# A change to a kernel

A Trainium2 kernel in raw Bass. Each change is traced through the code before it is run; then its result is given, and at the end why.

## The inputs

The reference program's inputs, by name, type and shape:

~~~text
x: float32 [6250, 256]
src: int32 [200000]
dst: int32 [200000]
L0_gnn_w1: float32 [256, 256]
L0_gnn_b1: float32 [256]
L0_gnn_g1: float32 [256]
L0_gnn_bt1: float32 [256]
L0_gnn_wg: float32 [512, 512]
L0_gnn_bg: float32 [512]
L0_gnn_gg: float32 [512]
L0_gnn_btg: float32 [512]
L0_gnn_w2: float32 [256, 512]
L0_gnn_b2: float32 [256]
L0_gnn_g2: float32 [256]
L0_gnn_bt2: float32 [256]
L0_ffn_Wr: float32 [256, 8]
L0_ffn_br: float32 [8]
L0_ffn_W1: float32 [8, 256, 256]
L0_ffn_b1: float32 [8, 256]
L0_ffn_g1: float32 [8, 256]
L0_ffn_be1: float32 [8, 256]
L0_ffn_m1: float32 [8, 256]
L0_ffn_v1: float32 [8, 256]
L0_ffn_W2: float32 [8, 256, 256]
L0_ffn_b2: float32 [8, 256]
L0_ffn_g2: float32 [8, 256]
L0_ffn_be2: float32 [8, 256]
L0_ffn_m2: float32 [8, 256]
L0_ffn_v2: float32 [8, 256]
L0_ffn_Wo: float32 [8, 256, 256]
L0_ffn_bo: float32 [8, 256]
~~~

## The kernel

This version passes the check below. Parts that the changes do not touch are left out, as marked.

~~~python
from contextlib import ExitStack
import numpy as np
import concourse.bass as bass
from concourse import mybir
F32 = mybir.dt.float32
F32R = mybir.dt.float32r
BF16 = mybir.dt.bfloat16
I32 = mybir.dt.int32
ALU = mybir.AluOpType
ACT = mybir.ActivationFunctionType
AXX = mybir.AxisListType.X
P = 128
N = 6250
C = 256
KC = C // P
E = 200000
NE = 8
NT = -(-N // P)
TPC = 7
NCH = NT // TPC
CW = TPC * P
NP = NT * P
TAIL = N - (NT - 1) * P
CUT = 512
PIECES = ((0, CUT), (CUT, CW - CUT))
# ... lines 26 to 37 left out
EPS = 1e-5
# ... lines 39 to 48 left out
        at, out = self.base, {}
# ... lines 50 to 54 left out
    def at(self, name, shape, dtype, offset):
        return self.nc.alloc_sbuf_tensor_at(name, shape, dtype, offset=offset)
def build(nc, io):
    ctx = ExitStack()
    with ctx:
        plan = Plan(nc)
        def sem(name):
            return ctx.enter_context(nc.semaphore(name))
        gates = {}
        def wait(eng, s, value):
            eng.wait_ge(s, value)
            if not isinstance(value, int):
                eng.sem_inc(gates[eng.engine], 1)
        for e, nm in ((nc.tensor, "pe"), (nc.vector, "dve"), (nc.scalar, "act"), (nc.gpsimd, "pool"), (nc.sync, "sp")):
            gates[e.engine] = sem("gate_" + nm)
        ztab = nc.dram_tensor("ztab", (NP, C), F32, kind="Internal").ap()
        res_d = nc.dram_tensor("res_d", (NP, C), F32, kind="Internal").ap()
# ... lines 72 to 76 left out
        ident = plan.at("ident", [P, P], F32, common["ident"])
        vecs = plan.at("vecs", [P, 512], F32, common["vecs"])
# ... lines 79 to 82 left out
        def sub(base, *names_sizes):
            at, out = base, {}
            for name, size in names_sizes:
                out[name] = at
                at += -(-size // 64) * 64
                assert at <= plan.top, (name, at, plan.top)
            return out
        off = {}
# ... lines 91 to 95 left out
        def vec(name, j=None):
            a, k = off[name]
            return vecs[:, a:a + k] if j is None else vecs[:, a + j:a + j + 1]
# ... lines 99 to 106 left out
        def dv(name, j=None):
            a, k = der[name]
            return vecs[:, a:a + k] if j is None else vecs[:, a + j:a + j + 1]
# ... lines 110 to 112 left out
        ps = ctx.enter_context(nc.psum_tensor("ps", [P, 8, 512], F32))
        def banks(b, n):
            return ps[:, b:b + n, :].rearrange("p b n -> p (b n)")
        def newton(dve, var, eps, sd, rs, t):
            dve.reciprocal(rs, sd)
            dve.drain()
            dve.tensor_tensor(t, rs, rs, ALU.mult)
            dve.drain()
            dve.scalar_tensor_tensor(out=t, in0=var, scalar=eps, in1=t, op0=ALU.add, op1=ALU.mult)
            dve.drain()
            dve.tensor_scalar(t, t, -0.5, 1.5, ALU.mult, ALU.add)
            dve.drain()
            dve.tensor_tensor(rs, rs, t, ALU.mult)
            dve.drain()
        def three(pe, out, pairs, first, last):
            n = len(pairs)
            for i, ((wh, wl), (xh, xl)) in enumerate(pairs):
                pe.matmul(out, wh, xh, start=first and i == 0, stop=False)
                pe.matmul(out, wh, xl, start=False, stop=False)
                r = pe.matmul(out, wl, xh, start=False, stop=last and i == n - 1)
# ... lines 133 to 138 stand in the diff
            eng.dma_start(tile[112:P - 1, :], full[112:P - 1, :]).then_inc(s, 16)
            eng.dma_start(tile[P - 1:P, 0:LASTW], dram[(P - 1) * WIN:E].rearrange("(a w) -> a w", a=1)).then_inc(s, 16)
        def tile_of(arr, c, t):
            return arr[:, bass.ds(c * TPC + t, 1), :].rearrange("p a n -> p (a n)")
        def layer_stats(dve, arr, c, s_done):
            for t in range(TPC):
                dve.bn_stats(st1[:, t, :], tile_of(arr, c, t))
            dve.drain()
            for t in range(TPC):
                dve.bn_aggr(mv1[:, t, :], st1[:, t, :])
            dve.drain()
            dve.sem_inc(s_done, 1)
        def layer_apply(dve, out, arr, c):
            for t in range(TPC):
                r = dve.tensor_scalar(out[:, t, :], tile_of(arr, c, t), mv1[:, t, 0:1], rs1[:, t:t + 1], ALU.subtract, ALU.mult)
            return r
# ... lines 155 to 179 left out
        s_x, s_xt, s_vec, s_w1, s_dst = sem("s_x"), sem("s_xt"), sem("s_vec"), sem("s_w1"), sem("s_dst")
        s_zero, s_idn, s_wh, s_wl, s_sgn = sem("s_zero"), sem("s_idn"), sem("s_wh"), sem("s_wl"), sem("s_sgn")
        s_mv, s_sd, s_h0, s_T, s_hi, s_lo = sem("s_mv"), sem("s_sd"), sem("s_h0"), sem("s_T"), sem("s_hi"), sem("s_lo")
        s_Z, s_zc, s_TT, s_tab, s_zst, s_zcopy = sem("s_Z"), sem("s_zc"), sem("s_TT"), sem("s_tab"), sem("s_zst"), sem("s_zcopy")
        s_xr, s_tfree, s_store = sem("s_xr"), sem("s_tfree"), sem("s_store")
        s_bnd, s_src = sem("s_bnd"), sem("s_src")
        s_bnv, s_bsd = sem("s_bnv"), sem("s_bsd")
        mv1 = fine[:, 0:14].rearrange("p (t n) -> p t n", n=2)
        sd1, rs1, t1 = fine[:, 14:21], fine[:, 21:28], fine[:, 28:35]
        st1 = fine[:, 40:82].rearrange("p (t n) -> p t n", n=6)
        bmv = fine[:, 90:98].rearrange("p (t n) -> p t n", n=2)
        bsd, brs, bt = fine[:, 100:104], fine[:, 104:108], fine[:, 108:112]
        def bn_vectors(dve, blocks, gamma, beta, a, c, s_var, s_sqrt, nth):
# ... lines 193 to 195 left out
            dve.sem_inc(s_var, 1)
# ... lines 197 to 204 left out
        def bn_sqrt(act, blocks, s_var, s_sqrt, nth):
            act.wait_ge(s_var, nth)
            act.activation(bsd[:, 0:blocks], bmv[:, 0:blocks, 1], ACT.Sqrt, bias=dv("eps")).then_inc(s_sqrt, 1)
        def rows(dram, c, last):
            return dram[bass.ds(c * CW, CW), :].rearrange("(t p) n -> p t n", p=P)
        with nc.Block() as block:
            @block.sync
            def _(sp):
                sp.dma_start(vecs[:, 0:nvec], io["vecs"]).then_inc(s_vec, 16)
                sp.dma_start(w1r[:], io["w1T"]).then_inc(s_w1, 16)
                def load(c):
                    sp.dma_start(x_all[:, bass.ds(c * TPC, TPC), :], rows(io["x"], c, False)).then_inc(s_x, 16)
                def store(c, last):
                    wait(sp, s_xr, c + 1)
                    sp.dma_start(rows(res_d, c, last), x_all[:, bass.ds(c * TPC, TPC), :]).then_inc(s_store, 16)
                    wait(sp, s_tab, c + 2)
                    sp.dma_start(rows(ztab, c, last), tabc[:]).then_inc(s_store, 16)
                    if not last:
                        sp.dma_start(rows(runs, c, last), tabc[:]).then_inc(s_store, 16)
                    else:
# ... lines 225 to 227 left out
                        sp.dma_start(runs[N - TAIL:N, :], tabc[0:TAIL, TPC - 1, :]).then_inc(s_store, 16)
                    wait(sp, s_store, 48 * c + (64 if last else 48))
                    sp.sem_inc(s_tfree, 1)
# ... lines 231 to 241 left out
                sp.dma_start(x_all[:, (c + 2) * TPC:NT - 1, :],
                             io["x"][a:a + (TPC - 1) * P, :].rearrange("(t p) n -> p t n", p=P)).then_inc(s_x, 16)
                sp.dma_start(x_all[0:TAIL, NT - 1, :], io["x"][N - TAIL:N, :]).then_inc(s_xt, 16)
# ... lines 245 to 248 left out
            def _(pool):
# ... lines 250 to 256 left out
                def body(c, last):
                    xs = x_all[:, bass.ds(c * TPC, TPC), :]
                    wait(pool, s_h0, c + 1)
                    pool.tensor_tensor(xs, xs, h0c[:], ALU.add).then_inc(s_xr, 1)
# ... lines 261 to 263 left out
            def _(act):
                act.sem_inc(s_tab, 1)
                act.wait_ge(s_w1, 16)
                act.activation(w1h[:], w1r[:], ACT.Copy).then_inc(s_wh, 1)
                act.wait_ge(s_sgn, 1)
                def root(c):
                    wait(act, s_mv, c + 1)
                    act.activation(sd1, mv1[:, :, 1], ACT.Sqrt, bias=dv("eps")).then_inc(s_sd, 1)
                def hi(c):
                    wait(act, s_T, c + 1)
                    act.activation(h0h[:], psk(), ACT.Copy).then_inc(s_hi, 1)
                def z_out(c):
                    wait(act, s_zst, c + 1)
                    for m in range(KC):
                        wait(act, s_Z, 2 * c + m + 1)
                        act.activation(zc[:, m, :], banks(4 + 2 * m, 2)[:, 0:CW], ACT.Identity,
                                       bias=dv("sb1", m), scale=dv("sgn", m)).then_inc(s_zc, 1)
                def keep(c):
# ... lines 282 to 285 left out
                    act.activation(tabc[:].rearrange("p t n -> p (t n)"), banks(4, 4)[:, 0:TPC * C], ACT.Copy).then_inc(s_tab, 1)
# ... lines 287 to 300 left out
            def _(dve):
                dve.memset(x_all[96:P, NT - 1, :], 0.0).then_inc(s_zero, 1)
                dve.sem_inc(s_tfree, 1)
                dve.sem_inc(s_zst, 1)
# ... lines 305 to 314 left out
                dve.sem_inc(s_sgn, 1)
                dve.wait_ge(s_wh, 1)
                dve.tensor_tensor(w1l[:], w1r[:], w1h[:].bitcast(F32), ALU.subtract).then_inc(s_wl, 1)
                def norm(c, last=False):
                    wait(dve, s_x, 16 * c + 16)
                    if last:
                        dve.wait_ge(s_xt, 16)
                    layer_stats(dve, x_all, c, s_mv)
                    wait(dve, s_sd, c + 1)
                    newton(dve, mv1[:, :, 1], EPS, sd1, rs1, t1)
                    if not (isinstance(c, int) and c == 0):
                        wait(dve, s_xr, c)
                    layer_apply(dve, h0c, x_all, c).then_inc(s_h0, 1)
                def low(c):
                    wait(dve, s_hi, c + 1)
                    dve.tensor_tensor(h0l[:], psk(), h0h[:].bitcast(F32), ALU.subtract).then_inc(s_lo, 1)
# ... lines 331 to 350 left out
            def _(pe):
# ... lines 352 to 424 left out
        with nc.Block() as block:
            @block.gpsimd
            def _(pool):
# ... lines 428 to 449 left out
            def _(act):
# ... lines 451 to 475 left out
            def _(sp):
# ... lines 477 to 493 left out
            def _(dve):
# ... lines 495 to 558 left out
            def _(pe):
# ... lines 560 to 569 left out
                with pe.Fori(0, NHALF) as j:
                    wait(pe, s_hl, j + 1)
                    for m in range(GM):
                        wait(pe, s_aev, GM * j + m + 1)
                        cols = slice(m * P, (m + 1) * P)
# ... lines 575 to 578 left out
        with nc.Block() as block:
            @block.vector
            def _(dve):
# ... lines 582 to 648 left out
            def _(pe):
# ... lines 650 to 661 left out
            def _(pool):
                pool.wait_ge(s_c3, 1)
                pool.indirect_dma_start(fix[:], None, runs, bass.IndirectOffsetOnAxis(ap=fixi[:], axis=0)).then_inc(s_fg, 16)
                pool.wait_ge(s_p2d, 1)
                pool.indirect_dma_start(runs, bass.IndirectOffsetOnAxis(ap=fixi[:], axis=0), fix[:], None).then_inc(s_fx, 16)
# ... lines 667 to 675 left out
        s_wb, s_wbh, s_wbl, s_px = sem("s_wb"), sem("s_wbh"), sem("s_wbl"), sem("s_px")
        s_gm = [sem(f"s_gm{t}") for t in range(TPC)]
        s_T3, s_md, s_mh, s_ml, s_G, s_gev = (sem("s3_" + k) for k in "T md mh ml G gev".split())
# ... lines 679 to 685 left out
        with nc.Block() as block:
            @block.sync
            def _(sp):
                sp.dma_start(wbr[:], io["wgT"][:, KC:2 * KC, :]).then_inc(s_wb, 16)
                sp.wait_ge(s_wb, 16)
            @block.gpsimd
            def _(pool):
                def body(c, last):
                    wait(pool, s_px, c + 1)
                    for t in range(TPC):
                        pool.indirect_dma_start(gm[:, t, :], None, runs,
                                                bass.IndirectOffsetOnAxis(ap=pos_stage[:, t:t + 1], axis=0)).then_inc(s_gm[t], 16)
                chunks(pool, body)
            @block.scalar
            def _(act):
                act.activation(pos_stage[:], pos_i[:, 0:TPC], ACT.Copy).then_inc(s_px, 1)
                act.wait_ge(s_wb, 16)
                act.activation(wbh[:], wbr[:], ACT.Copy).then_inc(s_wbh, 1)
                def step(c, par, first, last):
                    wait(act, s_T3, c + 1)
                    if not last:
                        act.activation(pos_stage[:], pos_i[:, bass.ds(c * TPC + TPC, TPC)], ACT.Copy).then_inc(s_px, 1)
                    wait(act, s_md, c + 1)
                    act.activation(mh[:, par, :, :], psk(), ACT.Copy).then_inc(s_mh, 1)
# ... lines 710 to 712 left out
            def _(dve):
                dve.sem_inc(s_gev, 2)
                dve.wait_ge(s_wbh, 1)
                dve.tensor_tensor(wbl[:], wbr[:], wbh[:].bitcast(F32), ALU.subtract).then_inc(s_wbl, 1)
# ... lines 717 to 722 left out
                def low(c, par):
                    wait(dve, s_mh, c + 1)
                    dve.tensor_tensor(ml[:, par, :, :], psk(), mh[:, par, :, :].bitcast(F32), ALU.subtract).then_inc(s_ml, 1)
                def g_out(c, m):
                    wait(dve, s_G, GM * c + m + 1)
                    gs = gT[:, m, bass.ds(c * CW, CW)]
                    dve.tensor_tensor(gs, banks(4 + 2 * (m % 2), 2)[:, 0:CW], gs, ALU.add).then_inc(s_gev, 1)
# ... lines 730 to 733 left out
                def step(c, par, first, last):
                    g_out(c, 0)
                    g_out(c, 1)
                    if not last:
                        diff(c + 1)
                    g_out(c, 2)
                    if not last:
                        low(c + 1, 1 - par)
                    g_out(c, 3)
                    dve.drain()
                    for m in range(GM):
                        stats(c, m, last)
# ... lines 746 to 751 left out
            def _(pe):
# ... lines 753 to 758 left out
                def step(c, par, first, last):
                    wait(pe, s_ml, c + 1)
                    for m in range(GM):
                        wait(pe, s_gev, GM * c + m + 1)
                        cols = slice(m * P, (m + 1) * P)
                        for b, (a, w) in enumerate(PIECES):
                            r = three(pe, ps[:, 4 + 2 * (m % 2) + b, 0:w],
                                      [((wbh[:, k, cols], wbl[:, k, cols]), (mh[:, par, k, a:a + w], ml[:, par, k, a:a + w]))
                                       for k in range(KC)], True, True)
                        r.then_inc(s_G, 1)
                        if m == 1 and not last:
                            turn(c + 1)
# ... lines 771 to 776 left out
        oT = plan.at("oT", [P, KC, NP], F32, q["oT"])
# ... lines 778 to 783 left out
        s_w2, s_w2h, s_w2l, s_u, s_uh, s_ul, s_O, s_oev = (sem("s4_" + k) for k in "w2 w2h w2l u uh ul O oev".split())
        with nc.Block() as block:
            @block.sync
            def _(sp):
                sp.dma_start(w2r[:], io["w2T"]).then_inc(s_w2, 16)
                sp.wait_ge(s_w2, 16)
            @block.scalar
            def _(act):
                act.wait_ge(s_w2, 16)
                act.activation(w2h[:], w2r[:], ACT.Copy).then_inc(s_w2h, 1)
                def body(c, last):
                    for j in range(2):
                        wait(act, s_ul, 2 * c + j + 1)
                        for k in range(GM):
                            r = act.activation(u[:, j, k, :], gT[:, k, bass.ds(c * CW + j * HW, HW)], ACT.Gelu_apprx_tanh,
                                               bias=dv("cg", k), scale=dv("ag", k))
                        r.then_inc(s_u, 1)
                        act.drain()
                        wait(act, s_O, 2 * c + j + 1)
                        act.activation(uh[:, j, :, :], u[:, j, :, :], ACT.Copy).then_inc(s_uh, 1)
# ... lines 804 to 806 left out
            def _(dve):
                dve.sem_inc(s_ul, 2)
                dve.sem_inc(s_oev, 2)
                dve.wait_ge(s_w2h, 1)
                dve.tensor_tensor(w2l[:], w2r[:], w2h[:].bitcast(F32), ALU.subtract).then_inc(s_w2l, 1)
                dve.wait_ge(s_w2l, 1)
                def low(n, j):
                    wait(dve, s_uh, n + 1)
                    dve.tensor_tensor(ul[:, j, :, :], u[:, j, :, :], uh[:, j, :, :].bitcast(F32), ALU.subtract).then_inc(s_ul, 1)
# ... lines 816 to 818 left out
                        r = dve.tensor_scalar(oT[:, m, bass.ds(n * HW, HW)], ps[:, 2 * j + m, 0:HW], vec("b2", m), None, ALU.add)
# ... lines 820 to 837 left out
            def _(pe):
                pe.sem_inc(s_O, 2)
                pe.wait_ge(s_w2l, 1)
                def body(c, last):
                    for j in range(2):
                        wait(pe, s_ul, 2 * c + j + 3)
                        wait(pe, s_oev, 2 * c + j + 1)
                        for m in range(KC):
                            cols = slice(m * P, (m + 1) * P)
                            r = three(pe, ps[:, 2 * j + m, 0:HW],
                                      [((w2h[:, k, cols], w2l[:, k, cols]), (uh[:, j, k, :], ul[:, j, k, :]))
                                       for k in range(GM)], True, True)
                        r.then_inc(s_O, 1)
                chunks(pe, body)
        q = sub(free0, ("oT", MAT), ("hnl", MAT), ("y", NT * C * 4), ("wv", NT * NE * 4),
                ("wraw", 3 * KC * C * 4), ("wh", 3 * KC * C * 4), ("wl", 3 * KC * C * 4), ("bufs", 0))
# ... lines 854 to 919 stand in the diff
                for l, (sc, bi) in enumerate((("fs1", "fc1"), ("fs2", "fc2"))):
                    i = str(l + 1)
                    dve.tensor_tensor(dv(sc), dv("fve")[:, 16 * l:16 * l + 16], vec("fg" + i), ALU.mult)
                    dve.tensor_tensor(dv(bi), vec("fb" + i), vec("fm" + i), ALU.subtract)
                    dve.drain()
# ... lines 925 to 1008 stand in the diff
        h1h = plan.at("h1h", [P, KC, CW], F32R, b["h1h"])
        h1l = plan.at("h1l", [P, KC, CW], F32R, b["h1l"])
        h2h = plan.at("h2h", [P, KC, CW], F32R, b["h2h"])
        h2l = plan.at("h2l", [P, KC, CW], F32R, b["h2l"])
        s_mm, s_ev, s_hl_, s_acc, s_l3b, s_wsh, s_wsl, s_ld, s_out, s_outx = (
            sem("s6_" + k) for k in "mm ev hl acc l3b wsh wsl ld out outx".split())
        s_raw2 = sem("s_raw2")
        def expert_loop(eng, body):
            with eng.Fori(0, NE - 1) as e:
                with eng.Fori(0, NCH - 1) as c:
                    body(e, c, False, False)
                body(e, NCH - 1, True, False)
            with eng.Fori(0, NCH - 1) as c:
                body(NE - 1, c, False, True)
            body(NE - 1, NCH - 1, True, True)
        def count(e, c):
            return e * NCH + c
        with nc.Block() as block:
            @block.sync
            def _(sp):
                sp.dma_start(wraw[:].rearrange("p a k n -> p (a k n)"), io["Wx"][1]).then_inc(s_raw2, 16)
                with sp.Fori(1, NE - 1) as e:
                    wait(sp, s_wsl, 3 * e + 1)
                    sp.dma_start(wraw[:].rearrange("p a k n -> p (a k n)"),
                                 io["Wx"][bass.ds(e + 1, 1)].rearrange("a p n -> p (a n)")).then_inc(s_raw2, 16)
                n0 = (NE - 1) * NCH * TPC + TPC
                with sp.Fori(0, NCH - 1) as c:
                    wait(sp, s_acc, (c + 1) * TPC + n0)
                    sp.dma_start(rows(io["out"], c, False), y[:, bass.ds(c * TPC, TPC), :]).then_inc(s_out, 16)
                sp.wait_ge(s_acc, NCH * TPC + n0)
                a = (NCH - 1) * CW
                sp.dma_start(io["out"][a:a + (TPC - 1) * P, :].rearrange("(t p) n -> p t n", p=P),
                             y[:, NT - TPC:NT - 1, :]).then_inc(s_out, 16)
                sp.dma_start(io["out"][N - TAIL:N, :], y[0:TAIL, NT - 1, :]).then_inc(s_outx, 16)
# ... lines 1043 to 1047 left out
            def _(act):
                def evac(n, layer, e, m, hi):
# ... lines 1050 to 1052 left out
                    act.activation(av[:, m, :], block_banks(m), ACT.Relu, bias=bdv(bi, 2 * e + m), scale=bdv(sc, 2 * e + m)).then_inc(s_ev, 1)
                    act.drain()
                    act.activation(hi[:, m, :], av[:, m, :], ACT.Copy).then_inc(s_ev, 1)
                def split(e, j):
                    if j == 0:
                        wait(act, s_raw2, 16 * e + 16)
                    act.activation(fwh[:, j, :, :], wraw[:, j, :, :], ACT.Copy).then_inc(s_wsh, 1)
                def body(e, c, end, over):
                    n = count(e, c)
                    if end and not over:
                        split(e, 0)
                    for m in range(KC):
                        evac(2 * n + 1, 2, e, m, h2h)
                    if end and not over:
                        split(e, 1)
                    if not (end and over):
                        for m in range(KC):
                            evac(2 * n + 2, 1, e + 1 if end else e, m, h1h)
                    if end and not over:
                        wait(act, s_l3b, TPC * n + TPC)
                        split(e, 2)
# ... lines 1074 to 1077 left out
            def _(dve):
                dve.sem_inc(s_hl_, 2)
                dve.sem_inc(s_acc, TPC)
                dve.sem_inc(s_wsl, 1)
                def low(n, m, hi, lo):
                    wait(dve, s_ev, 4 * n + 2 * m + 2)
                    dve.tensor_tensor(lo[:, m, :], av[:, m, :], hi[:, m, :].bitcast(F32), ALU.subtract).then_inc(s_hl_, 1)
                def split(e, j):
                    wait(dve, s_wsh, 3 * e + j + 1)
                    dve.tensor_tensor(fwl[:, j, :, :], wraw[:, j, :, :], fwh[:, j, :, :].bitcast(F32), ALU.subtract).then_inc(s_wsl, 1)
                def body(e, c, end, over):
                    n = count(e, c)
                    if end and not over:
                        split(e, 0)
                    for m in range(KC):
                        low(2 * n + 1, m, h2h, h2l)
                    if end and not over:
                        split(e, 1)
                    if not (end and over):
                        low(2 * n + 2, 0, h1h, h1l)
                    for t in range(TPC):
                        if t == 2 and not (end and over):
# ... lines 1100 to 1106 stand in the diff
                        split(e, 2)
                for m in range(KC):
                    low(0, m, h1h, h1l)
                expert_loop(dve, body)
            @block.tensor
            def _(pe):
                def layer(j, src_h, src_l, at):
                    for m in range(KC):
                        cols = slice(m * P, (m + 1) * P)
                        for bk, (a, w) in enumerate(PIECES):
                            r = three(pe, ps[:, 2 * m + bk, 0:w],
                                      [((fwh[:, j, k, cols], fwl[:, j, k, cols]), (src_h(k, a, w), src_l(k, a, w)))
                                       for k in range(KC)], True, True)
                        r.then_inc(s_mm, 1)
                        yield
                def L1(n, c):
# ... lines 1123 to 1131 left out
                def body(e, c, end, over):
                    n = count(e, c)
                    wait(pe, s_wsl, 3 * e + 1 if not isinstance(e, int) else 3 * e + 1)
                    L2(2 * n + 1)
                    if not (end and over):
                        if end:
                            wait(pe, s_wsl, 3 * e + 2)
                        L1(2 * n + 2, 0 if end else c + 1)
                    wait(pe, s_hl_, 4 * n + 6)
                    for t in range(TPC):
                        wait(pe, s_acc, n * TPC + t + (5 if t < TPC - 4 else 4))
                        for k in range(KC):
                            st = slice(t * P, (t + 1) * P)
                            o = ps[:, 4 + t % 4, 0:C]
                            pe.matmul(o, h2h[:, k, st], fwh[:, 2, k, :], start=k == 0, stop=False)
                            pe.matmul(o, h2l[:, k, st], fwh[:, 2, k, :], start=False, stop=False)
                            last = pe.matmul(o, h2h[:, k, st], fwl[:, 2, k, :], start=False, stop=k == KC - 1)
# ... lines 1149 to 1155 stand in the diff
    from concourse.bass_utils import run_bass_kernel_spmd as run
    a = {k: np.ascontiguousarray(v) for k, v in inputs.items()}
    def cols(v):
        return np.ascontiguousarray(np.reshape(v, (-1, P)).T)
# ... lines 1160 to 1176 stand in the diff
    io = {k: nc.dram_tensor("in_" + k, v.shape, I32 if v.dtype.kind == "i" else F32, kind="ExternalInput").ap() for k, v in data.items()}
    io["out"] = nc.dram_tensor("out", (N, C), F32, kind="ExternalOutput").ap()
    build(nc, io)
    r = run(nc, [{"in_" + k: v for k, v in data.items()}], core_ids=[0])
    return r.results[0]["out"]
~~~

## The check

Each version is built for the chip and then run in the instruction-level simulator with its race detector on. The run must end, and the outputs must be finite and agree with the reference within bounds. A version can fail by a data race, a semaphore race, a deadlock, NaN or inf, wrong values, a read of memory that it has not written, or a refusal by the build. The simulator fills memory that was never written with NaN and refuses most reads of bytes that still belong to an earlier tile. The race detector takes semaphore waits and drains, with what follows from them, as order. Queue order serves between TensorE's matmuls and transposes, except in the row-tile case below; on another engine it does not order a compute instruction's write after an earlier compute instruction's read, whatever the distance. It also counts as data races, when nothing orders them, two engines on one PSUM bank and 32-partition quadrant, reads included; two matmuls from different row tiles of one tiling mode into one bank and quadrant; and two Pool instructions in which different Q7 cores both read or both write the same 16 partitions, the cores being counted from each operand's start partition. A wait on an engine's compute instruction covers its earlier compute instructions. Most reads of SBUF or PSUM bytes last written under another tensor's name are refused, padding included.

## Change 1, to the kernel above

~~~diff
--- before.py
+++ after.py
@@ -133,6 +133,8 @@
             return r
         def psk():
             return ps[:, 0:4, :].rearrange("p (k b) n -> p k (b n)", k=KC)[:, :, 0:CW]
+        def banks47():
+            return ps[:, 4:8, :].rearrange("p (k b) n -> p k (b n)", k=KC)[:, :, 0:CW]
         def windows(eng, tile, dram, s):
             full = dram[0:(P - 1) * WIN].rearrange("(p w) -> p w", w=WIN)
             eng.dma_start(tile[0:112, :], full[0:112, :]).then_inc(s, 16)
@@ -854,66 +856,124 @@
         hnh = plan.at("hnh", [P, KC, NP], F32R, q["oT"])
         hnl = plan.at("hnl", [P, KC, NP], F32R, q["hnl"])
         y = plan.at("y", [P, NT, C], F32, q["y"])
-        wv = plan.at("wv", [P, NT, NE], F32, q["wv"])
+        wv = plan.at("wv", [P, NT * NE], F32, q["wv"])
         wraw = plan.at("wraw", [P, 3, KC, C], F32, q["wraw"])
         fwh = plan.at("fwh", [P, 3, KC, C], F32R, q["wh"])
         fwl = plan.at("fwl", [P, 3, KC, C], F32R, q["wl"])
-        b = sub(q["bufs"], ("v", KC * CW * 4), ("hn", TPC * C * 4), ("wr", KC * P * 4), ("wrh", KC * P * 4), ("wrl", KC * P * 4),
-                ("lg", CW * 4), ("sm", 4 * TPC * NE * 4), ("wT", CW * 4), ("bo", C * 4))
+        b = sub(q["bufs"], ("v", KC * CW * 4), ("hn", TPC * C * 4), ("hnc", KC * CW * 4), ("wT", CW * 4),
+                ("wc", TPC * NE * 4), ("mx", 2 * NT * 4), ("bo", C * 4), ("wr", KC * NE * 4), ("brb", NE * 4), ("one", P * 4))
         v = plan.at("v", [P, KC, CW], F32, b["v"])
         hn = plan.at("hn", [P, TPC, C], F32, b["hn"])
-        wrr = plan.at("wrr", [P, KC, P], F32, b["wr"])
-        wrh = plan.at("wrh", [P, KC, P], F32R, b["wrh"])
-        wrl = plan.at("wrl", [P, KC, P], F32R, b["wrl"])
-        lg = plan.at("lg", [NE, CW], F32, b["lg"])
-        sm = plan.at("sm", [P, 4, TPC, NE], F32, b["sm"])
-        wT = plan.at("wT", [NE, CW], F32, b["wT"])
+        hnc = plan.at("hnc", [P, KC, CW], F32, b["hnc"])
+        wTc = plan.at("wTc", [NE, CW], F32, b["wT"])
+        wc = plan.at("wc", [P, TPC, NE], F32, b["wc"])
+        mx = plan.at("mx", [P, 2, NT], F32, b["mx"])
         bo = plan.at("bo", [NE, C], F32, b["bo"])
-        s_wr, s_wrh, s_wrl, s_res, s_v, s_V, s_x1, s_mv2, s_sd2, s_hn, s_N, s_nh, s_nl, s_L, s_lg, s_S, s_sub, s_exp, s_w, s_wT, s_wTs, s_B, s_y0, s_wr0 = (
-            sem("s5_" + k) for k in "wr wrh wrl res v V x1 mv2 sd2 hn N nh nl L lg S sub exp w wT wTs B y0 wr0".split())
-        s_raw, s_fh, s_fl, s_fsd, s_fv = sem("s_raw"), sem("s_fh"), sem("s_fl"), sem("s_fsd"), sem("s_fv")
+        wr = plan.at("wr", [P, KC, NE], F32, b["wr"])
+        br_row = plan.at("br_row", [1, NE], F32, b["brb"])
+        one_row = plan.at("one_row", [1, P], F32, b["one"])
+        s_wr, s_one, s_res, s_v, s_V, s_x1, s_mv2, s_sd2, s_hn, s_N, s_nh, s_nl, s_L, s_lg, s_sub, s_exp, s_w, s_wc, s_wT, s_wTs, s_B, s_y0 = (
+            sem("s5_" + k) for k in "wr one res v V x1 mv2 sd2 hn N nh nl L lg sub exp w wc wT wTs B y0".split())
+        s_raw, s_fh, s_fl, s_fsd, s_lgz = sem("s_raw"), sem("s_fh"), sem("s_fl"), sem("s_fsd"), sem("s_lgz")
+        LOGITS = slice(CUT - 2 * P, CUT - 2 * P + TPC * NE)
         with nc.Block() as block:
             @block.sync
             def _(sp):
-                sp.dma_start(y[:, 0:NT, :], res_d.rearrange("(t p) n -> p t n", p=P)).then_inc(s_res, 16)
+                sp.dma_start(wr[:], io["Wr"]).then_inc(s_wr, 16)
+                sp.dma_start(br_row[:], io["br"]).then_inc(s_wr, 16)
                 sp.dma_start(bo[:], io["bo"]).then_inc(s_wr, 16)
-                sp.wait_ge(s_wr0, 1)
-                sp.dma_start(wrr[:, :, 0:NE], io["Wr"]).then_inc(s_wr, 16)
+                def load(c):
+                    sp.dma_start(y[:, bass.ds(c * TPC, TPC), :], rows(res_d, c, False)).then_inc(s_res, 16)
+                load(0)
+                with sp.Fori(1, NCH) as c:
+                    wait(sp, s_res, 16 * c)
+                    load(c)
                 sp.dma_start(wraw[:].rearrange("p a k n -> p (a k n)"), io["Wx"][0]).then_inc(s_raw, 16)
                 sp.wait_ge(s_raw, 16)
             @block.scalar
             def _(act):
-                act.wait_ge(s_wr, 32)
-                act.activation(wrh[:], wrr[:], ACT.Copy).then_inc(s_wrh, 1)
+                def v_in(c):
+                    for k in range(KC):
+                        r = act.activation(v[:, k, :], oT[:, k, bass.ds(c * CW, CW)], ACT.Identity, bias=dv("c2", k), scale=dv("a2", k))
+                    r.then_inc(s_v, 1)
+                def root(c):
+                    wait(act, s_mv2, c + 1)
+                    act.activation(sd1, mv1[:, :, 1], ACT.Sqrt, bias=dv("eps")).then_inc(s_sd2, 1)
+                def parts(c):
+                    wait(act, s_N, c + 1)
+                    act.activation(hnh[:, :, bass.ds(c * CW, CW)], banks47(), ACT.Copy)
+                    act.activation(hnc[:], banks47(), ACT.Copy).then_inc(s_nh, 1)
+                def logits(c):
+                    wait(act, s_L, c + 1)
+                    act.activation(wv[:, bass.ds(c * TPC * NE, TPC * NE)], ps[:, 3, LOGITS], ACT.Copy).then_inc(s_lg, 1)
+                def step(c, more):
+                    parts(c)
+                    root(c + 1)
+                    logits(c)
+                    if more:
+                        wait(act, s_V, c + 2)
+                        v_in(c + 2)
+                v_in(0)
+                root(0)
+                wait(act, s_V, 1)
+                v_in(1)
+                with act.Fori(0, NCH - 2) as c:
+                    step(c, True)
+                step(NCH - 2, False)
+                parts(NCH - 1)
+                logits(NCH - 1)
+                act.wait_ge(s_sub, 1)
+                act.activation(wv[:], wv[:], ACT.Exp).then_inc(s_exp, 1)
+                act.activation(dv("fsd"), vecs[:, off["v1"][0]:off["v1"][0] + 32], ACT.Sqrt, bias=dv("epsb")).then_inc(s_fsd, 1)
                 act.wait_ge(s_raw, 16)
                 act.activation(fwh[:], wraw[:], ACT.Copy).then_inc(s_fh, 1)
-                act.wait_ge(s_fv, 1)
-                act.activation(dv("fsd"), vecs[:, off["v1"][0]:off["v1"][0] + 32], ACT.Sqrt, bias=dv("epsb")).then_inc(s_fsd, 1)
+                act.wait_ge(s_w, 1)
+                def wts(c):
+                    act.activation(wc[:].rearrange("p t n -> p (t n)"), wv[:, bass.ds(c * TPC * NE, TPC * NE)], ACT.Copy).then_inc(s_wc, 1)
+                wts(0)
                 def body(c, last):
-                    at = bass.ds(c * CW, CW)
-                    wait(act, s_V, c + 1)
-                    for k in range(KC):
-                        r = act.activation(v[:, k, :], oT[:, k, at], ACT.Identity, bias=dv("c2", k), scale=dv("a2", k))
-                    r.then_inc(s_v, 1)
-                    wait(act, s_mv2, c + 1)
-                    act.activation(sd1, mv1[:, :, 1], ACT.Sqrt, bias=dv("eps")).then_inc(s_sd2, 1)
-                    wait(act, s_N, c + 2)
-                    act.activation(hnh[:, :, at], psk(), ACT.Copy).then_inc(s_nh, 1)
-                    wait(act, s_L, c + 1)
-                    act.activation(lg[:], banks(4, 2)[0:NE, 0:CW], ACT.Identity, bias=vec("br", 0)[0:NE, :]).then_inc(s_lg, 1)
-                    wait(act, s_sub, c + 1)
-                    act.activation(sm[:, 1, :, :], sm[:, 0, :, :], ACT.Exp).then_inc(s_exp, 1)
                     wait(act, s_wT, c + 1)
-                    act.activation(wT[:], banks(4, 2)[0:NE, 0:CW], ACT.Copy).then_inc(s_wTs, 1)
+                    wait(act, s_B, c + 1)
+                    act.activation(wTc[:], banks(4, 2)[0:NE, 0:CW], ACT.Copy).then_inc(s_wTs, 1)
+                    if not last:
+                        wts(c + 1)
                 chunks(act, body)
             @block.vector
             def _(dve):
-                dve.memset(wrr[:], 0.0).then_inc(s_wr0, 1)
-                dve.sem_inc(s_fv, 1)
-                dve.wait_ge(s_wrh, 1)
-                dve.tensor_tensor(wrl[:], wrr[:], wrh[:].bitcast(F32), ALU.subtract).then_inc(s_wrl, 1)
-                dve.wait_ge(s_fh, 1)
-                dve.tensor_tensor(fwl[:], wraw[:], fwh[:].bitcast(F32), ALU.subtract).then_inc(s_fl, 1)
+                dve.memset(one_row[:], 1.0).then_inc(s_one, 1)
+                def x_one(c):
+                    ych = y[:, bass.ds(c * TPC, TPC), :].rearrange("p t n -> p (t n)")
+                    wait(dve, s_res, 16 * c + 16)
+                    wait(dve, s_V, c + 1)
+                    dve.tensor_tensor(ych, banks(0, 4)[:, 0:TPC * C], ych, ALU.add).then_inc(s_x1, 1)
+                    dve.drain()
+                    layer_stats(dve, y, c, s_mv2)
+                def norm(c):
+                    wait(dve, s_sd2, c + 1)
+                    newton(dve, mv1[:, :, 1], EPS, sd1, rs1, t1)
+                    layer_apply(dve, hn, y, c).then_inc(s_hn, 1)
+                def low(c):
+                    wait(dve, s_nh, c + 1)
+                    at = bass.ds(c * CW, CW)
+                    dve.tensor_tensor(hnl[:, :, at], banks47(), hnh[:, :, at].bitcast(F32), ALU.subtract).then_inc(s_nl, 1)
+                x_one(0)
+                norm(0)
+                with dve.Fori(0, NCH - 1) as c:
+                    x_one(c + 1)
+                    low(c)
+                    norm(c + 1)
+                low(NCH - 1)
+                w3 = wv[:].rearrange("p (t n) -> p t n", n=NE)
+                dve.wait_ge(s_lg, NCH)
+                dve.tensor_reduce(mx[:, 0, :], w3, AXX, ALU.max)
+                dve.drain()
+                dve.tensor_tensor(w3, w3, mx[:, 0, :].unsqueeze(2).to_broadcast([P, NT, NE]), ALU.subtract).then_inc(s_sub, 1)
+                dve.wait_ge(s_exp, 1)
+                dve.tensor_reduce(mx[:, 0, :], w3, AXX, ALU.add)
+                dve.drain()
+                dve.reciprocal(mx[:, 1, :], mx[:, 0, :])
+                dve.drain()
+                dve.tensor_tensor(w3, w3, mx[:, 1, :].unsqueeze(2).to_broadcast([P, NT, NE]), ALU.mult).then_inc(s_w, 1)
                 dve.wait_ge(s_fsd, 1)
                 a0 = off["v1"][0]
                 newton(dve, vecs[:, a0:a0 + 32], BN_EPS, dv("fsd"), dv("fve"), dv("ft"))
@@ -925,84 +985,65 @@
                     dve.tensor_tensor(dv(bi), dv(bi), dv(sc), ALU.mult)
                     dve.drain()
                     dve.tensor_tensor(dv(bi), dv(bi), vec("fbe" + i), ALU.add)
-                dve.wait_ge(s_res, 16)
-                dve.wait_ge(s_fl, 1)
+                dve.wait_ge(s_fh, 1)
+                dve.tensor_tensor(fwl[:], wraw[:], fwh[:].bitcast(F32), ALU.subtract).then_inc(s_fl, 1)
+                dve.sem_inc(s_y0, 1)
                 def body(c, last):
                     ych = y[:, bass.ds(c * TPC, TPC), :].rearrange("p t n -> p (t n)")
-                    wait(dve, s_V, c + 2)
-                    dve.tensor_tensor(ych, banks(0, 4)[:, 0:TPC * C], ych, ALU.add).then_inc(s_x1, 1)
-                    dve.drain()
-                    for t in range(TPC):
-                        dve.bn_stats(st1[:, t, :], y[:, bass.ds(c * TPC + t, 1), :].rearrange("p a n -> p (a n)"))
-                    dve.drain()
-                    for t in range(TPC):
-                        dve.bn_aggr(mv1[:, t, :], st1[:, t, :])
-                    dve.drain()
-                    dve.sem_inc(s_mv2, 1)
-                    wait(dve, s_sd2, c + 1)
-                    newton(dve, mv1[:, :, 1], EPS, sd1, rs1, t1)
-                    wait(dve, s_N, c + 1)
-                    for t in range(TPC):
-                        r = dve.tensor_scalar(hn[:, t, :], y[:, bass.ds(c * TPC + t, 1), :].rearrange("p a n -> p (a n)"),
-                                              mv1[:, t, 0:1], rs1[:, t:t + 1], ALU.subtract, ALU.mult)
-                    r.then_inc(s_hn, 1)
-                    wait(dve, s_nh, c + 1)
-                    at = bass.ds(c * CW, CW)
-                    dve.tensor_tensor(hnl[:, :, at], psk(), hnh[:, :, at].bitcast(F32), ALU.subtract).then_inc(s_nl, 1)
-                    wait(dve, s_S, c + 1)
-                    lt = ps[:, 6, 0:TPC * NE].rearrange("p (t n) -> p t n", n=NE)
-                    mx = sm[:, 3, :, 0:1]
-                    dve.tensor_reduce(mx.rearrange("p t a -> p (t a)"), lt, AXX, ALU.max)
-                    dve.drain()
-                    dve.tensor_tensor(sm[:, 0, :, :], lt, mx.to_broadcast([P, TPC, NE]), ALU.subtract).then_inc(s_sub, 1)
-                    wait(dve, s_exp, c + 1)
-                    dve.tensor_reduce(mx.rearrange("p t a -> p (t a)"), sm[:, 1, :, :], AXX, ALU.add)
-                    dve.drain()
-                    dve.reciprocal(sm[:, 3, :, 1:2], mx)
-                    dve.drain()
-                    dve.tensor_tensor(sm[:, 2, :, :], sm[:, 1, :, :], sm[:, 3, :, 1:2].to_broadcast([P, TPC, NE]), ALU.mult)
-                    dve.drain()
-                    dve.sem_inc(s_w, 1)
-                    dve.tensor_copy(wv[:, bass.ds(c * TPC, TPC), :], sm[:, 2, :, :])
-                    wait(dve, s_B, c + 1)
+                    wait(dve, s_B, c + 2)
                     dve.tensor_tensor(ych, banks(0, 4)[:, 0:TPC * C], ych, ALU.add).then_inc(s_y0, 1)
-                dve.sem_inc(s_y0, 1)
                 chunks(dve, body)
             @block.tensor
             def _(pe):
-                pe.sem_inc(s_V, 1)
-                pe.sem_inc(s_N, 1)
-                pe.wait_ge(s_wrl, 1)
-                def body(c, last):
+                pe.wait_ge(s_one, 1)
+                pe.wait_ge(s_wr, 48)
+                def turn_v(c):
                     wait(pe, s_v, c + 1)
-                    wait(pe, s_y0, c + 1)
                     for t in range(TPC):
                         for k in range(KC):
                             r = pe.transpose(banks(0, 4)[:, t * C + k * P:t * C + (k + 1) * P], v[:, k, t * P:(t + 1) * P], ident[:])
                     r.then_inc(s_V, 1)
+                def turn_n(c):
                     wait(pe, s_hn, c + 1)
                     for t in range(TPC):
                         for k in range(KC):
-                            r = pe.transpose(banks(2 * k, 2)[:, t * P:(t + 1) * P], hn[:, t, k * P:(k + 1) * P], ident[:])
+                            r = pe.transpose(banks(4 + 2 * k, 2)[:, t * P:(t + 1) * P], hn[:, t, k * P:(k + 1) * P], ident[:])
                     r.then_inc(s_N, 1)
+                def logits(c):
+                    wait(pe, s_nh, c + 1)
+                    wait(pe, s_x1, min(c + 2, NCH) if isinstance(c, int) else c + 2)
+                    for t in range(TPC):
+                        out = ps[:, 3, LOGITS.start + t * NE:LOGITS.start + (t + 1) * NE]
+                        pe.matmul(out, one_row[:], br_row[:], start=True, stop=False)
+                        for k in range(KC):
+                            r = pe.matmul(out, hnc[:, k, t * P:(t + 1) * P], wr[:, k, :], start=False, stop=k == KC - 1)
+                    r.then_inc(s_L, 1)
+                turn_v(0)
+                with pe.Fori(0, NCH - 1) as c:
+                    wait(pe, s_x1, c + 1)
+                    turn_v(c + 1)
+                    turn_n(c)
+                    logits(c)
                     wait(pe, s_nl, c + 1)
-                    for bk, (a, w) in enumerate(PIECES):
-                        r = three(pe, ps[:, 4 + bk, 0:w],
-                                  [((wrh[:, k, :], wrl[:, k, :]),
-                                    (hnh[:, k, bass.ds(c * CW + a, w)], hnl[:, k, bass.ds(c * CW + a, w)])) for k in range(KC)], True, True)
-                    r.then_inc(s_L, 1)
                     wait(pe, s_lg, c + 1)
+                turn_n(NCH - 1)
+                logits(NCH - 1)
+                pe.wait_ge(s_nl, NCH)
+                def turn_w(c):
+                    wait(pe, s_wc, c + 1)
                     for t in range(TPC):
-                        r = pe.transpose(ps[:, 6, t * NE:(t + 1) * NE], lg[:, t * P:(t + 1) * P], ident[0:NE, 0:NE])
-                    r.then_inc(s_S, 1)
-                    wait(pe, s_w, c + 1)
+                        r = pe.transpose(banks(4, 2)[0:NE, t * P:(t + 1) * P], wc[:, t, :], ident[:])
+                    r.then_inc(s_wT, 1)
+                turn_w(0)
+                pe.sem_inc(s_B, 1)
+                def body(c, last):
+                    wait(pe, s_wTs, c + 1)
+                    wait(pe, s_y0, c + 1)
                     for t in range(TPC):
-                        r = pe.transpose(banks(4, 2)[0:NE, t * P:(t + 1) * P], sm[:, 2, t, :], ident[:])
-                    r.then_inc(s_wT, 1)
-                    wait(pe, s_wTs, c + 1)
-                    for t in range(TPC):
-                        r = pe.matmul(banks(0, 4)[:, t * C:(t + 1) * C], wT[:, t * P:(t + 1) * P], bo[:], start=True, stop=True)
+                        r = pe.matmul(banks(0, 4)[:, t * C:(t + 1) * C], wTc[:, t * P:(t + 1) * P], bo[:], start=True, stop=True)
                     r.then_inc(s_B, 1)
+                    if not last:
+                        turn_w(c + 1)
                 chunks(pe, body)
         b = sub(q["bufs"], ("a", 2 * CW * 4), ("h1h", KC * CW * 4), ("h1l", KC * CW * 4), ("h2h", KC * CW * 4), ("h2l", KC * CW * 4))
         av = plan.at("av", [P, 2, CW], F32, b["a"])
@@ -1100,7 +1141,7 @@
                             low(2 * n + 2, 1, h1h, h1l)
                         wait(dve, s_l3b, n * TPC + t + 1)
                         yt = y[:, bass.ds(c * TPC + t, 1), :].rearrange("p a n -> p (a n)")
-                        wt = wv[:].rearrange("p t n -> p (t n)")[:, bass.ds((c * TPC + t) * NE + e, 1)]
+                        wt = wv[:, bass.ds((c * TPC + t) * NE + e, 1)]
                         dve.scalar_tensor_tensor(out=yt, in0=ps[:, 4 + t % 4, 0:C], scalar=wt, in1=yt,
                                                  op0=ALU.mult, op1=ALU.add).then_inc(s_acc, 1)
                     if end and not over:
@@ -1149,7 +1190,7 @@
                         last.then_inc(s_l3b, 1)
                 L1(0, 0)
                 expert_loop(pe, body)
-VECS = [("b1", 2), ("g1", 2), ("bt1", 2), ("bg", 4), ("gg", 4), ("btg", 4), ("b2", 2), ("g2", 2), ("bt2", 2), ("br", 1),
+VECS = [("b1", 2), ("g1", 2), ("bt1", 2), ("bg", 4), ("gg", 4), ("btg", 4), ("b2", 2), ("g2", 2), ("bt2", 2),
         ("fb1", 16), ("fg1", 16), ("fbe1", 16), ("fm1", 16), ("v1", 16), ("v2", 16), ("fb2", 16), ("fg2", 16), ("fbe2", 16), ("fm2", 16)]
 def kernel(**inputs):
     from concourse import bacc
@@ -1160,17 +1201,15 @@
     def blocks(w):
         return np.ascontiguousarray(w.reshape(w.shape[0] // P, P, w.shape[1]).transpose(1, 0, 2))
     g, f = "L0_gnn_", "L0_ffn_"
-    br = np.zeros((P, 1), np.float32)
-    br[0:NE, 0] = a[f + "br"]
     named = {"b1": a[g + "b1"], "g1": a[g + "g1"], "bt1": a[g + "bt1"], "bg": a[g + "bg"], "gg": a[g + "gg"], "btg": a[g + "btg"],
              "b2": a[g + "b2"], "g2": a[g + "g2"], "bt2": a[g + "bt2"],
              "fb1": a[f + "b1"], "fg1": a[f + "g1"], "fbe1": a[f + "be1"], "fm1": a[f + "m1"], "v1": a[f + "v1"],
              "fb2": a[f + "b2"], "fg2": a[f + "g2"], "fbe2": a[f + "be2"], "fm2": a[f + "m2"], "v2": a[f + "v2"]}
     data = {
         "x": a["x"], "src": a["src"], "dst": a["dst"],
-        "vecs": np.concatenate([br if n == "br" else cols(named[n]) for n, _ in VECS], axis=1),
+        "vecs": np.concatenate([cols(named[n]) for n, _ in VECS], axis=1),
         "w1T": blocks(a[g + "w1"].T), "wgT": blocks(a[g + "wg"].T), "w2T": blocks(a[g + "w2"].T),
-        "Wr": blocks(a[f + "Wr"]), "bo": a[f + "bo"],
+        "Wr": blocks(a[f + "Wr"]), "br": a[f + "br"].reshape(1, NE), "bo": a[f + "bo"],
         "Wx": np.stack([np.concatenate([blocks(a[f + k][e]).reshape(P, KC * C) for k in ("W1", "W2", "Wo")], axis=1) for e in range(NE)]),
     }
     nc = bacc.Bacc("TRN2", target_bir_lowering=False, num_devices=1)
~~~

### Trace

1. The diff, hunk by hunk.
- Hunk 1 adds `banks47()`: banks 4 to 7 as [P, 2, 896].
- Hunk 2 flattens `wv`, adds `hnc`, `wTc`, `wc`, `mx`, `wr`, `br_row`, `one_row`, and sets `LOGITS` = slice(256, 312). The `y` load becomes per chunk on `s_res`. ScalarE gets `v_in`, `root`, `parts`, `logits`; VectorE gets `x_one`, `norm`, `low` and one softmax over all of `wv`.
- Hunk 3 moves the `fwl` split and rewrites TensorE: `turn_v` (banks 0 to 3), `turn_n` (banks 4 to 7), `logits` (bank 3), `turn_w`, and the `bo` loop.
- Hunks 4 to 6 change the `wt` index, drop `br` from `VECS`, and pass `br` as a [1, 8] input.

2. Constants. NT = 49, NCH = 7, CW = 896, TPC*C = 1792. `turn_v` fills banks 0 to 2 and columns 0 to 255 of bank 3. The logits take columns 256 to 311 of bank 3. `chunks` is left out; its use suggests body(c, last) for c = 0 to 6.

3. Deadlock in phase one? TensorE trip c needs `s_x1` ≥ c+1, `s_v` ≥ c+2, `s_hn` ≥ c+1, `s_nh` ≥ c+1, `s_x1` ≥ c+2, then `s_nl` ≥ c+1 and `s_lg` ≥ c+1.
- Trip 0: `x_one(0)` gives `s_x1` 1 after `turn_v(0)`. `v_in(1)` follows `root(0)` and `wait(act, s_V, 1)`. `turn_v(1)` gives `s_V` 2, so `x_one(1)` runs; `norm(0)` came before it. `parts(0)` follows `turn_n(0)`, `root(1)` gets `s_mv2` 2, and `logits(0)` finishes on both engines.
- Trip 5 needs `s_v` 7: `step(4, True)` issues `v_in(6)`.
- The last `logits(6)` waits for min(8, 7) = 7, which `x_one(6)` gives.
No cycle forms.

4. Bank 3 with three users. The PSUM page of the Trainium skill says two engines collide on one bank and quadrant even at disjoint columns.
- `x_one(c+1)` reads bank 3; TensorE `logits(c)` waits `s_x1` ≥ c+2 first.
- ScalarE `logits(c)` waits `s_L` ≥ c+1, which comes after that same read.
- `turn_v(c+2)` comes after `wait(pe, s_lg, c + 1)`, and `x_one(c+2)` waits on `turn_v(c+2)`.
- After the loop, `s_lg` ≥ 6 was awaited, so `logits(6)` follows ScalarE's read of chunk 5.
- The `bo` matmuls wait `s_wTs`, which follows `s_wc`, `s_w`, and VectorE's `wait_ge(s_lg, NCH)`.
Bank 3 has one engine at a time.

5. Banks 4 to 7. `low(c)` waits `s_nh`, raised by the second copy of `parts(c)`, which covers the first. `turn_n(c+1)` follows `wait(pe, s_nl, c + 1)`. `turn_w(0)` follows `pe.wait_ge(s_nl, NCH)`. `turn_w(c+1)` follows `s_wTs` ≥ c+1, the read of banks 4 and 5. Ordered.

6. Write after read in SBUF.
- `v`: `v_in(c+2)` waits `s_V` ≥ c+2, raised by `turn_v(c+1)`, the last reader.
- `hn`: the removed `wait(dve, s_N, c + 1)` is replaced by `low(c)` waiting `s_nh` ≥ c+1, which follows `s_N` ≥ c+1, before `norm(c+1)`.
- `hnc`: `parts(c+1)` waits `s_N` ≥ c+2 from `turn_n(c+1)`, a later TensorE instruction than the `logits(c)` matmuls; that wait covers them.
- `mv1`: `layer_apply(c)` reads it, and `x_one(c+1)` drains before `bn_aggr`. `root(c)` was awaited through `s_sd2`.
- `sd1`: `root(c+1)` waits `s_mv2` ≥ c+2, raised after drains that follow `newton`.
- `rs1`: drains of `x_one(c+1)` lie between `layer_apply(c)` and the next `reciprocal`.

7. The `y` loads. `wait(sp, s_res, 16 * c)` keeps one DMA in flight, so 16c+16 means chunks 0 to c landed. `s_wr` is awaited only at 48, all three loads.

8. Softmax. ScalarE's seven `wv` writes are covered by `s_lg` ≥ 7. The subtract reads `mx[:, 0, :]`; the second `tensor_reduce` overwrites it after `s_exp`, which follows `s_sub`, the subtract's own increment. `Exp` follows `s_sub`; `wts` follows `s_w`. All 392 columns of `wv` are written.

9. Phase two counts. `s_B` starts at 1, and matmul c makes it c+2.
- ScalarE body c waits `s_wT` ≥ c+1 and `s_B` ≥ c+1, so matmul c−1 has read `wTc`, and `turn_w(c)` has read `wc` before `wts(c+1)`.
- VectorE add c waits c+2; matmul c waits `s_y0` ≥ c+1, add c−1.
- Can different increments meet a wait? `pe.sem_inc(s_B, 1)` precedes ScalarE's wait for 1; matmul 0 needs `s_wTs` 1, which follows that wait. `dve.sem_inc(s_y0, 1)` is likewise separated from add 0 through `s_B` ≥ 2.
- Add c rewrites `ych`, last read by `layer_apply`; the drains of the softmax lie between.

10. Removed waits. `dve.wait_ge(s_fl, 1)` goes; `fwl` is read only in the next block, which the passing version also enters with plain engine writes such as `y` outstanding, and the block boundary code is not printed. `s_fv` guarded a read of `vecs` written blocks earlier. `dv("fsd")` is still awaited through `s_fsd`. Line 920 to 924 are unchanged and follow a `newton` drain.

11. The one-row matmul. `pe.matmul(out, one_row[:], br_row[:], start=True)` has K = 1, M = 128; the next matmul into the same columns has K = 128. Is this two row tiles in one bank? Both operands start at partition 0. The check counts different row tiles of one tiling mode; the K = 1 matmuls all use row tile 0, and the K = 128 ones use the whole array, another mode. The `bo` matmuls with K = 8 also start at partition 0. Queue order then serves.

12. Accumulation bits. Each t starts with `start=True`, which clears bits over bank 3 but keeps data; earlier groups are already stopped. The two later matmuls add on columns the bias matmul set. The logits are hn·Wr + br in F32, token-major, matching `wv[:, (c*TPC + t)*NE + e]`. `turn_w` transposes [128, 8] into [8, 128].

13. Legality and space. Operands are F32 in SBUF with PSUM outputs; VectorE instructions take one PSUM input each. `bufs` here comes to 3×7168 + 3584 + 256 + 448 + 1024 + 64 + 64 + 512 = 27,456 bytes, below the next phase's 5×7168 = 35,840 at the same base. Semaphores: 27 before, 27 after. `wr`, `br_row`, `bo` come by DMA and `one_row` by memset under their own names, awaited through `s_wr` and `s_one`. `c + 1 + 1` style expressions on loop registers also occur in the passing code's `low(c + 1, ...)`; register use cannot be totalled.

14. Weighing. No fault is certain. The riskiest new access is bank 3 shared by `turn_v`, the logits matmuls and two readers, closed by `wait(pe, s_x1, ... c + 2)` and `wait(pe, s_lg, c + 1)`. Residual risks are the K = 1 matmul being counted as a row-tile conflict and a build refusal. The forecast is a pass.

Verdict before the run: it passes the check (chance of passing: 72 in 100).

### Result

The version passed the check.

## Why change 1 passed

A near version failed with a data race:

~~~text
PsumBankConflict: PSUM bank conflict (core 0): PE WRITE(ps) and the earlier DVE READ(ps) both use PSUM bank 3, partitions 0-31, and nothing orders them: the earlier instruction is DVE instruction #2454 and engine PE is only synchronized with DVE instructions through #2453.
Prior Instruction I-3774 : DVE TensorTensor out=[dt.float32@y_3560_set:R[DVE_tmp_3781][[12544, 128], [1, 1792]]] in=[dt.float32@ps_set:[[4096, 128], [1, 1792]], dt.float32@y_3560_set:R[DVE_tmp_3781][[12544, 128], [1, 1792]]] op=AluOpType.add  update:S[s5_x1]++1
[cut]
~~~

From that version to this one:

~~~diff
--- before.py
+++ after.py
@@ -1012,4 +1012,5 @@
                 def logits(c):
                     wait(pe, s_nh, c + 1)
+                    wait(pe, s_x1, min(c + 2, NCH) if isinstance(c, int) else c + 2)
                     for t in range(TPC):
                         out = ps[:, 3, LOGITS.start + t * NE:LOGITS.start + (t + 1) * NE]
~~~

The weakest place is PSUM bank 3. `banks(0, 4)[:, 0:TPC * C]` spans 1792 columns: banks 0 to 2 and columns 0 to 255 of bank 3. `LOGITS` puts the logits matmuls at columns 256 to 311 of that bank. The rule comes from the Trainium skill, "PSUM — Partial Sum Buffer": two engines on one bank and quadrant collide even at disjoint columns. The message applies the same rule.

In trip c, `x_one(c + 1)` reads bank 3 and raises `s_x1` to c+2. `wait(pe, s_nh, c + 1)` only reaches back through `turn_n(c)` to `norm(c)`, which VectorE issues before `x_one(c + 1)`. The loop's `wait(pe, s_x1, c + 1)` covers `x_one(c)` only. The line `wait(pe, s_x1, min(c + 2, NCH) if isinstance(c, int) else c + 2)` puts the matmuls after the read.

The near version lacks that line. Its message names I-3774, a 1792-wide add from `ps` into `y` that updates `s5_x1`, which is the add in `x_one`. The PE write is not printed; it is likely the first `one_row` matmul of `logits`. By the skill page such an overlap raises `PSUM_COLLISION` on a chip (not run). The pass settles nothing about the chip.

The trace in hindsight. Step 4 decided it, naming the `s_x1` ≥ c+2 wait. One count is false: step 13's "27 before, 27 after" is 29 before (24 + 5) and 27 after (22 + 5). The 27,456 and 35,840 byte totals recount correctly.

Steps 2 and 9 rested on the left-out `chunks`. Step 10 rested on the unprinted block boundary and closed partly on the passing version's behaviour. Step 11 inferred how the check groups tiling modes.

The pass settles, for the checker only, the K = 1 row-tile doubt, the build and register doubts, and the removed `s_fl` wait.

To carry over. When a change places a new matmul output in the unused columns of a PSUM bank that another engine reads, check in every trip that TensorE is ordered after the latest read of that bank, by a wait on its increment or on something that follows it, not only after the previous chunk's. Disjoint columns in one bank and quadrant give no protection.
